# A change to a kernel

A Trainium2 kernel in raw Bass. Each change is traced through the code before it is run; then its result is given, and at the end why.

## The inputs

The reference program's inputs, by name, type and shape:

~~~text
x: float32 [8, 1024, 128]
adj: int32 [1024, 1024]
L0_gnn_Wq: float32 [128, 128]
L0_gnn_bq: float32 [128]
L0_gnn_Wk: float32 [128, 128]
L0_gnn_bk: float32 [128]
L0_gnn_Wv: float32 [128, 128]
L0_gnn_bv: float32 [128]
L0_gnn_Wo: float32 [128, 128]
L0_gnn_bo: float32 [128]
L0_gnn_gamma: float32 [128]
L0_gnn_beta: float32 [128]
L1_gnn_W: float32 [4, 128, 32]
L1_gnn_a: float32 [4, 64]
L2_gnn_W: float32 [8, 128, 16]
L2_gnn_a_src: float32 [8, 16]
L2_gnn_a_dst: float32 [8, 16]
L2_gnn_beta_tilde: float32 []
L2_gnn_W_out: float32 [128, 128]
L3_gnn_W1: float32 [128, 128]
L3_gnn_W2: float32 [128, 128]
L3_gnn_W3: float32 [128, 128]
~~~

## The kernel

This version passes the check below. Parts that the changes do not touch are left out, as marked.

~~~python
from contextlib import ExitStack
import concourse.bass as bass
from concourse import mybir
F32 = mybir.dt.float32
F32R = mybir.dt.float32r
BF16 = mybir.dt.bfloat16
I32 = mybir.dt.int32
F8 = mybir.dt.float8e4
ALU = mybir.AluOpType
ACT = mybir.ActivationFunctionType
AX = mybir.AxisListType
RMAX = bass.bass_isa.ReduceOp.max
RADD = bass.bass_isa.ReduceOp.add
P = 128
B, N, F = 8, 1024, 128
T = N // P
HALF = 512
# ... lines 18 to 45 left out
        self.prior = sb("prior", [P, 1], F32)
# ... lines 47 to 55 left out
class Norm:
# ... lines 57 to 67 left out
    def dve_moments(self, eng, n):
# ... lines 69 to 74 left out
        eng.tensor_scalar(c.minus_mean[:, :], c.moments[:, :, 0], -1.0, None, ALU.mult)
        eng.tensor_scalar(c.var_eps[:, :], c.moments[:, :, 1], EPS, None, ALU.add).then_inc(self.var_done, 1)
    def pool_rstd(self, eng, n):
# ... lines 78 to 81 left out
        eng.tensor_tensor(c.offset[:, :], c.minus_mean[:, :], c.rstd[:, :], ALU.mult).then_inc(self.offset_done, 1)
# ... lines 83 to 98 left out
def wait_apart(c, eng, sem, value):
    eng.wait_ge(sem, value)
    eng.sem_inc(c.passed, 1)
# ... lines 102 to 115 left out
def project_rows(eng, out, w, h_t):
    for i in range(2):
        ins = eng.matmul(out[:, i * HALF:(i + 1) * HALF], w, h_t[:, i * HALF:(i + 1) * HALF],
                         start=True, stop=True)
    return ins
def layer0(c, x_in, adj_t, w):
    nc = c.nc
    H, DH = 4, F // 4
    STEPS = 2 * T
    COPIES = 4
# ... lines 126 to 131 stand in the diff
        sb = lambda name, shape, dt=F32: c.sb(name, shape, dt, ctx)
        bound = sb("bound", [P, len(CLIPPED), N])
        lost = sb("lost", [P, len(MASKED), N], F8)
        minus = sb("minus", [P, P], BF16)
        chunk = sb("chunk", [P, T, HALF])
        pick = sb("pick", [P, 48])
        inv_all = sb("inv_all", [P, 2, 2, HALF])
        wq, wk, wv, wo = (sb(k, [P, F]) for k in ("wq", "wk", "wv", "wo"))
        bq, bk, bv = sb("bq", [P, 1]), sb("bk", [P, 1]), sb("bv", [P, 1])
        gamma, beta = (sb(k, [P, F]) for k in ("gamma", "beta"))
        const3, ones3 = sb("const3", [3, F], BF16), sb("ones3", [3, P], BF16)
        square, norm, widest = (sb(k, [P, 12]) for k in ("square", "norm", "widest"))
        pr = sb("pr", [P, 8])
        split = sb("split", [P, 2, N], F32R)
        qs = [sb(f"qs{i}", [P, H, N], F32R) for i in range(2)]
        ks = [sb(f"ks{i}", [P, H, N], F32R) for i in range(2)]
        v = [sb(f"v{i}", [P, T, F]) for i in range(2)]
        w_add, a_add = v[1][:, 0:2, :], v[1][:, 2:6, :]
        e = sb("e", [P, 4, 2, HALF])
# ... lines 151 to 157 stand in the diff
        ctx_sb = sb("ctx_sb", [P, 2, 2, HALF])
        late = sb("late", [P, 4, F])
        u = c.h_t[:, 0:HALF].rearrange("p (t f) -> p t f", t=4)
        stats2, moments2 = sb("stats2", [P, 4, 6]), sb("moments2", [P, 4, 2])
        var2, rstd2, minus_mean2, offset2 = (sb(k, [P, 4]) for k in ("var2", "rstd2", "minus_mean2", "offset2"))
        s_ps = c.ps("s_ps", [P, 2, 2, HALF], ctx)
        ctx_ps = c.ps("ctx_ps", [P, HALF], ctx)
        sum_bank = c.ps("sum_ps", [P, HALF], ctx)
        sum_ps = sum_bank[:, 0:QUARTER]
# ... lines 167 to 172 left out
        bounded, consts = c.sem("bounded"), c.sem("consts")
# ... lines 174 to 177 left out
        s_ready, exp_done, p_ready, pv_done = (c.sem(k) for k in ("s_ready", "exp_done", "p_ready", "pv_done"))
        summed, inverted, inv_stored, chunk_copied, pair_weighed, added, ctx_ready = (
            c.sem(k) for k in ("summed", "inverted", "inv_stored", "chunk_copied", "pair_weighed", "added", "ctx_ready"))
        inv_loaded = [c.sem("inv_loaded_a"), c.sem("inv_loaded_b")]
        o_projected, u_ready = c.sem("o_projected"), c.sem("u_ready")
        stats2_done, moments2_done, var2_done, rstd2_done, offset2_done, u_normed, u_scaled, x_shifted, x_updated = (
            c.sem(k) for k in ("stats2_done", "moments2_done", "var2_done", "rstd2_done", "offset2_done", "u_normed",
                               "u_scaled", "x_shifted", "x_updated0"))
        add_loaded, wa_steps, prior_steps, prior_ready = (
# ... lines 187 to 193 stand in the diff
                sp.dma_start(c.x[:, b, :, :], x_in[b].rearrange("(t p) f -> p t f", p=P)).then_inc(done, 16)
            load_x(0, x_loaded[0])
            for dst, name in ((wq, "wq_t"), (wk, "wk_t"), (wv, "wv_t"), (bq, "bq"), (bk, "bk")):
                sp.dma_start(dst[:, :], w[name]).then_inc(loaded, 16)
            for t in range(T):
                sp.dma_start(adj_in[t // 4][:, t % 4, :], adj_t[t * P:(t + 1) * P, :]).then_inc(adj_loaded[t // 4], 16)
            for dst, name in ((wo, "wo_t"), (bv, "bv")):
                sp.dma_start(dst[:, :], w[name]).then_inc(late_loaded, 16)
            sp.dma_start(const[:, 1, :], w["bo"]).then_inc(late_loaded, 16)
            for dst, name in ((gamma, "gamma"), (beta, "beta")):
                sp.dma_start(dst[:, :], w[name].partition_broadcast(P)).then_inc(late_loaded, 16)
            for n in HEADS:
                sp.dma_start(w_add[:, n - 1, :], w[f"w_{n}"]).then_inc(add_loaded, 16)
                for k in range(2):
                    sp.dma_start(a_add[:, 2 * (n - 1) + k, :],
                                 w[f"a_{n}"][k * F:(k + 1) * F].partition_broadcast(P)).then_inc(add_loaded, 16)
            sp.dma_start(pr[:, 0:1], w["beta_tilde"].partition_broadcast(P)).then_inc(add_loaded, 16)
            load_x(1, x_loaded[1])
            def stack(n, par, dst, parts, split_done, stacked):
                sp.wait_ge(split_done, n + 1)
                for copy in range(COPIES):
                    for h in range(H):
                        sp.dma_start(dst[par][copy * DH:(copy + 1) * DH, h, :].bitcast(F32),
                                     split[h * DH:(h + 1) * DH, parts[copy], :].bitcast(F32)).then_inc(stacked, 16)
            def stack_q(n, par):
                stack(n, par, qs, (0, 0, 1, 1), q_split, q_stacked)
            def stack_k(n, par):
                stack(n, par, ks, (0, 1, 0, 1), k_split, k_stacked)
# ... lines 222 to 243 stand in the diff
                        load_x(n, x_loaded[2])
                    sp.wait_ge(const_steps, 6)
# ... lines 246 to 265 stand in the diff
            pool.memset(c.ident[:, :], 0.0).then_inc(consts, 1)
            pool.memset(c.ones[:, :], 1.0)
            pool.memset(c.mhalf[:, :], -0.5)
            pool.wait_ge(consts, 1)
            pool.affine_select(out=c.ident[:, :], in_=c.ident[:, :], compare_op=ALU.not_equal, fill=1.0, base=0,
                               pattern=[[-1, P]], channel_multiplier=1).then_inc(consts, 1)
# ... lines 272 to 278 stand in the diff
                pool.partition_all_reduce(norm[:, :], square[:, :], P, RADD).then_inc(wa_steps, 1)
            def rstd_out(b, half):
                m = 2 * b + half
                pool.wait_ge(var2_done, m + 1)
                pool.tensor_tensor(rstd2[:, :], var2[:, :], c.mhalf[:, 0:4], ALU.pow).then_inc(rstd2_done, 1)
                pool.wait_ge(rstd2_done, m + 1)
                pool.tensor_tensor(offset2[:, :], minus_mean2[:, :], rstd2[:, :], ALU.mult).then_inc(offset2_done, 1)
            def stage(b, par, first, more):
                if more and not first:
                    wait_apart(c, pool, nm.h_ready, nm.upto(b - 1))
                    pool.tensor_copy(late[:, :, :], c.h[:, 1 - par, 4:8, :]).then_inc(late_ready, 1)
                if more:
# ... lines 291 to 299 left out
        def _(pe):
# ... lines 301 to 303 left out
            pe.wait_ge(consts, 4)
            def turn(n, par):
                if not (isinstance(n, int) and n == 0):
# ... lines 307 to 324 left out
            def scores(b, par, i, hp):
                half, jt = divmod(i, T)
                pe.wait_ge(exp_done, 32 * b + 2 * i + hp + 1)
                for j in range(2):
                    ins = pe.matmul(s_ps[:, hp, j, :], ks[par][:, 2 * hp + j, jt * P:(jt + 1) * P],
                                    qs[par][:, 2 * hp + j, half * HALF:(half + 1) * HALF], start=True,
                                    stop=jt not in MASKED)
                    if jt in MASKED:
                        ins = pe.matmul(s_ps[:, hp, j, :], minus[:, :],
                                        lost[:, MASKED.index(jt), half * HALF:(half + 1) * HALF], start=False, stop=True)
                ins.then_inc(s_ready, 1)
# ... lines 336 to 349 stand in the diff
                pe.wait_ge(chunk_copied, 16 * b + i + 1)
                for h in range(H):
                    ins = pe.matmul(ctx_ps[h * DH:(h + 1) * DH, :], v[par][:, i % T, h * DH:(h + 1) * DH],
                                    e[:, 2 * (i % 2) + h // 2, h % 2, :], start=True, stop=True,
                                    tile_position=(0, h * DH))
                ins.then_inc(pv_done, 1)
            def output(b, half):
                m = 2 * b + half
# ... lines 358 to 361 left out
                for k in range(2):
                    for t in range(4):
                        ins = pe.matmul(aux_t[:, t, :], ctx_sb[:, half, k, t * P:(t + 1) * P], wo[:, :], start=False,
# ... lines 365 to 369 left out
            def stage(b, par, first, more):
                n = b + 1
                if first:
                    stacks(b)
                    for hp in range(2):
                        scores(b, par, 0, hp)
                    pe.wait_ge(v_ready, b + 1)
                for i in range(STEPS):
                    before = (b, par, i - 1) if i >= 1 else (b - 1, 1 - par, STEPS - 1)
# ... lines 379 to 392 stand in the diff
                        output(b - 1, 0)
                    if more:
                        if i == 4:
                            turn(n, 1 - par)
                        elif i == 7:
                            q(n)
                        elif i == 9:
                            k(n)
                        elif i == 12:
                            vv(n)
                    if i == 14:
                        if more:
# ... lines 405 to 407 left out
            def tail():
                sums(B - 1, STEPS - 1)
                values(B - 1, 1, STEPS - 1)
# ... lines 411 to 414 left out
        def _(act):
# ... lines 416 to 419 left out
            def h_t(n):
                act.wait_ge(v_projected, n + 1)
                if not (isinstance(n, int) and n == 0):
# ... lines 423 to 435 left out
            def normed(b, half):
                m = 2 * b + half
# ... lines 438 to 454 left out
            def exps(b, i, hp):
                act.wait_ge(s_ready, 32 * b + 2 * i + hp + 65)
                if hp == 0:
                    act.wait_ge(pv_done, 16 * b + i + 1)
                act.activation(e[:, 2 * (i % 2) + hp, :, :], s_ps[:, hp, :, :], ACT.Exp,
                               scale=SCALE).then_inc(exp_done, 1)
            def copy_chunk(b, i):
                act.wait_ge(pv_done, 16 * b + i + 3)
                act.wait_ge(pair_weighed, 8 * b + i // 2 + 1)
                act.activation(chunk[:, i % T, :], ctx_ps[:, :], ACT.Copy).then_inc(chunk_copied, 1)
# ... lines 465 to 475 stand in the diff
                    elif i == 4 and not first:
                        normed(b - 1, 0)
                    if more:
                        if i == 3:
                            if not first:
                                act.wait_ge(u_ready, 2 * b + 1)
                                act.wait_ge(late_ready, b)
                            nm.act_h(act, n, 1 - par)
                        elif i == 6:
                            h_t(n)
                        elif i == 8:
                            q(n)
                        elif i == 11:
                            k(n)
                        elif i == 13:
                            v_out(n, 1 - par)
            def tail():
                copy_chunk(B - 1, STEPS - 2)
                copy_chunk(B - 1, STEPS - 1)
# ... lines 495 to 500 left out
        def _(dve):
            dve.sem_inc(u_ready, 2)
            dve.sem_inc(x_updated, 2)
            dve.sem_inc(pair_weighed, 4)
            dve.wait_ge(loaded, 80)
            dve.wait_ge(consts, 4)
            def const_rows():
                dve.wait_ge(const_steps, 1)
                total, rest, tail_part = (const[:, k, :] for k in range(3))
                dve.scalar_tensor_tensor(out=total, in0=sum_bank[0:1, 0:F], scalar=float(T), in1=rest, op0=ALU.mult,
# ... lines 511 to 519 left out
            def additive_weights():
                dve.wait_ge(add_loaded, 16 * 7)
                for n in HEADS:
                    for k in range(2):
                        a = a_add[:, 2 * (n - 1) + k, :]
                        dve.tensor_tensor(a, a, w_add[:, n - 1, :], ALU.mult)
                dve.memset(pr[:, 5:6], 1e-6)
                dve.tensor_scalar(pr[:, 1:2], pr[:, 0:1], -1.0, None, ALU.mult).then_inc(wa_steps, 1)
# ... lines 528 to 533 left out
                for at, n in ((0, 1), (4, 2)):
                    d = c.wa[n][:, 1, :]
                    ins = dve.tensor_tensor(square[:, at:at + HEADS[n]], d, d, ALU.mult)
                ins.then_inc(wa_steps, 1)
            def finish_additive_weights():
# ... lines 539 to 544 left out
                dve.tensor_tensor(c.prior[:, :], pr[:, 7:8], pr[:, 6:7], ALU.mult)
                dve.tensor_scalar(c.wide[:, :], widest[:, 0:1], MAX_SPREAD ** 2 / (2 * F), None, ALU.is_gt)
            def bounds(part):
                dve.wait_ge(adj_loaded[part], 64)
                for t in range(4 * part, 4 * part + 4):
                    if t in MASKED:
                        ins = dve.tensor_scalar(lost[:, MASKED.index(t), :], adj_in[part][:, t % 4, :], 0, EDGE,
                                                ALU.is_equal, ALU.mult, saturate=False)
                    else:
                        ins = dve.tensor_scalar(bound[:, CLIPPED.index(t), :], adj_in[part][:, t % 4, :], 0, CLIP_HI,
                                                ALU.not_equal, ALU.mult)
# ... lines 556 to 564 left out
            def prepare(n, par):
# ... lines 566 to 568 left out
                dve.tensor_scalar(minus[:, :], c.ident[:, :], NEG, None, ALU.mult)
# ... lines 570 to 576 left out
                const_rows()
                finish_additive_weights()
            def clip(b, i, hp):
                half, jt = divmod(i, T)
                dve.wait_ge(exp_done, 32 * b + 2 * i + hp + 3)
                tile = e[:, 2 * (i % 2) + hp, :, :]
                if jt in MASKED:
                    dve.tensor_scalar(tile, tile, CLIP_LO, CLIP_HI, ALU.max, ALU.min).then_inc(p_ready, 1)
                    return
# ... lines 586 to 607 stand in the diff
            def residual(b, par, half, kept):
                m = 2 * b + half
                dve.wait_ge(o_projected, m + 1)
                if kept:
                    dve.wait_ge(late_ready, b + 1)
                dve.tensor_tensor(u[:, :, :], aux_t[:, 0:4, :], late[:, :, :] if kept else c.h[:, par, 4 * half:4 * half + 4, :],
                                  ALU.add).then_inc(u_ready, 1)
                dve.wait_ge(u_ready, m + 3)
                for t in range(4):
# ... lines 617 to 623 left out
                dve.tensor_scalar(minus_mean2[:, :], moments2[:, :, 0], -1.0, None, ALU.mult)
                dve.tensor_scalar(var2[:, :], moments2[:, :, 1], EPS, None, ALU.add).then_inc(var2_done, 1)
            def update(b, half):
                m = 2 * b + half
                all_rows = lambda t, k: t[:, :].unsqueeze(1).to_broadcast([P, k, F])
                xb, xh = c.x[:, b, :, :], c.x[:, b, 4 * half:4 * half + 4, :]
                if half == 0:
                    dve.tensor_tensor(xb, xb, all_rows(beta, T), ALU.add).then_inc(x_shifted, 1)
                dve.wait_ge(u_normed, m + 1)
                dve.tensor_tensor(u[:, :, :], u[:, :, :], all_rows(gamma, 4), ALU.mult).then_inc(u_scaled, 1)
                dve.wait_ge(u_scaled, m + 1)
                dve.wait_ge(x_shifted, b + 1)
                dve.tensor_tensor(xh, xh, u[:, :, :], ALU.add).then_inc(x_updated, 1)
                dve.wait_ge(x_updated, m + 3)
            def stage(b, par, first, more):
                n = b + 1
                if first:
                    dve.wait_ge(x_loaded[1], 16)
# ... lines 642 to 656 stand in the diff
                    if not first:
                        if i == 2:
                            residual(b - 1, 1 - par, 0, False)
                        elif i == 5:
                            update(b - 1, 0)
                        elif i == 14:
                            residual(b - 1, 1 - par, 1, more)
                    if more:
                        if i == 0:
                            nm.dve_stats(dve, n)
                        elif i == 1:
                            nm.dve_moments(dve, n)
                        elif i == 8:
                            low(n, q_hi, bq, q_split)
                        elif i == 11:
# ... lines 672 to 685 stand in the diff
class Shared:
    def __init__(self, c, ctx):
        sb = lambda name, shape, dt=F32: c.sb(name + "12", shape, dt, ctx)
        self.wh = sb("wh", [P, N])
        self.s_row = sb("s_row", [2 * HEADS[1], N])
        self.parts = [sb(f"parts{i}_", [P, T * 8 * 3 * 2 * 17]) for i in range(2)]
        self.s_all = sb("s_all", [P, 2, N])
        self.g = sb("g", [P, RING, T, N], F8)
        self.sums = [sb(f"sums{i}_", [P, T * 8 * 2 * 17]) for i in range(2)]
# ... lines 695 to 697 left out
        self.acc = c.ps("acc12", [P, 4, HALF], ctx)
        self.post = c.ps("post12", [P, 2, HALF], ctx)
        self.aux = c.ps("aux12", [P, N], ctx)
class Additive:
    def __init__(self, c, ctx, layer, shared, w, prev):
        self.c, self.layer, self.w, self.prev, self.after = c, layer, w, prev, None
        if prev:
            prev.after = self
        H = self.H = HEADS[layer]
        DH = self.DH = F // H
        W1 = self.W1 = DH + 1
# ... lines 709 to 723 left out
        self.inv = sb("inv", [P, H, T])
# ... lines 725 to 727 left out
        self.acc, self.post, self.aux = shared.acc, shared.post, shared.aux
# ... lines 729 to 735 left out
        self.s_dram = c.nc.dram_tensor("s_rows" + L, (2, H, N), F32, kind="Internal").ap()
# ... lines 737 to 756 left out
        self.combined, self.inverted, self.out_ready, self.x_updated = (
            sem(k) for k in ("combined", "inverted", "out_ready", "x_updated"))
# ... lines 759 to 767 left out
    def opens(self, b):
        return isinstance(b, int) and b == 0 and self.prev is not None
# ... lines 770 to 776 left out
    def sp_head(self, sp, b, par, h):
# ... lines 778 to 786 left out
        sp.dma_start(self.s_all[:, h % 2, :], self.s_dram[par, h, :].partition_broadcast(P)).then_inc(self.s_loaded[h % 2], 16)
# ... lines 788 to 802 left out
        c, H = self.c, self.H
# ... lines 804 to 808 left out
    def pe_rows(self, pe, n, par):
        pe.wait_ge(self.sd_ready, n + 1)
        for i in range(2):
            ins = pe.matmul(self.aux[0:self.H, i * HALF:(i + 1) * HALF], self.wa[:, 0, :],
                            self.c.h_t[:, i * HALF:(i + 1) * HALF], start=True, stop=True)
        ins.then_inc(self.row_projected, 1)
    def pe_bases(self, pe, b, par, its):
        H, W1 = self.H, self.W1
        for it in its:
            if self.opens(b) and it < 2:
                wait_apart(self.c, pe, self.prev.base_ready, T * B + it - 1)
            elif it >= 2 or not (isinstance(b, int) and b == 0):
                wait_apart(self.c, pe, self.base_ready, T * b + it - 1)
            for jt in range(T):
                ins = pe.matmul(self.post[:, it % 2, 0:H * 3 * W1].rearrange("p (h k c) -> p h k c", h=H, k=3),
                                self.c.edge[:, jt, it * P:(it + 1) * P], self.upper[par][:, jt, :, :, W1:2 * W1],
                                start=(jt == 0), stop=(jt == T - 1))
            ins.then_inc(self.base_summed, 1)
    def pe_head(self, pe, b, par, h, its):
# ... lines 828 to 831 left out
        for it in its:
# ... lines 833 to 838 left out
            for jt in range(T):
                ins = pe.matmul(self.acc[:, bank, o:o + self.NS], self.g[:, h % RING, jt, it * P:(it + 1) * P],
                                self.upper[par][:, jt, h, :, :].rearrange("p q c -> p (q c)"),
                                start=(jt == 0), stop=(jt == T - 1))
# ... lines 843 to 856 left out
    def act_wh(self, act, n, par):
# ... lines 858 to 860 left out
        elif not (isinstance(n, int) and n == 0):
# ... lines 862 to 871 left out
        prior = {"bias": self.c.prior[:, 0:1]} if self.layer == 2 else {}
        act.activation(self.keyf[:, :, :, 0], self.dz[:, :, :], ACT.Exp, **prior)
        act.activation(self.keyf[:, :, :, 1], self.dz[:, :, :], ACT.Exp, scale=0.2, **prior).then_inc(self.factors, 1)
    def act_ratios(self, act, n, par):
        if not (isinstance(n, int) and n < 2):
# ... lines 877 to 879 left out
    def act_head(self, act, b, par, h, tiles):
# ... lines 881 to 887 left out
        for jt in tiles:
            act.activation(self.g[:, h % RING, jt, :], self.s_all[:, h % 2, :], ACT.Relu,
                           bias=self.steep_d[par][:, jt, h:h + 1], scale=STEEP,
# ... lines 891 to 902 left out
    def dve_sd(self, dve, n, par):
# ... lines 904 to 910 left out
        dve.tensor_scalar(self.steep_d[par][:, :, :], sd[:, :, 1, :], STEEP, None, ALU.mult)
        dve.tensor_scalar(self.minus_d[par][:, :, :], sd[:, :, 1, :], -1.0, None, ALU.mult).then_inc(self.d_ready, 1)
    def dve_zs(self, dve, n, par):
        dve.wait_ge(self.top_ready, n + 1)
        if not (isinstance(n, int) and n == 0):
# ... lines 916 to 920 left out
        dve.tensor_scalar(self.z_ratio[:, :, :], self.z[:, :, :], -0.8, MAX_SPREAD, ALU.mult,
                          ALU.min).then_inc(self.z_parts, 1)
    def dve_weigh(self, dve, n, par):
# ... lines 924 to 927 left out
        for k in range(2):
            dve.tensor_tensor(to[:, :, k, 0:self.DH], self.wh.rearrange("p t h d -> p (t h) d"),
                              f[:, :, k:k + 1].to_broadcast([P, T * self.H, self.DH]), ALU.mult)
        dve.tensor_copy(to[:, :, :, self.DH], f).then_inc(self.vals_ready, 1)
# ... lines 932 to 937 left out
    def dve_edges(self, dve):
        dve.wait_ge(self.adj_loaded, 16 * T)
        for t in range(T):
            ins = dve.tensor_scalar(self.c.edge[:, t, :], self.adj_in[t], 0, EDGE, ALU.is_gt, ALU.mult, saturate=False)
        ins.then_inc(self.edge_ready, 1)
        dve.wait_ge(self.edge_ready, 1)
    def dve_head(self, dve, b, par, h):
# ... lines 945 to 950 left out
        for jt in range(self.SC, T):
            dve.tensor_scalar(self.g[:, h % RING, jt, :], self.s_all[:, h % 2, :], self.minus_d[par][:, jt, h:h + 1], EDGE,
                              ALU.is_gt, ALU.mult, saturate=False).then_inc(self.own_ready, 1)
        for half in range(2):
            if half == 0:
# ... lines 956 to 959 left out
            some = slice(MID * half, MID * half + MID)
# ... lines 961 to 963 left out
    def dve_sums(self, dve, b, par, h):
        READS, PER = self.READS, self.PER
        for k in range(READS):
            dve.wait_ge(self.acc_summed, READS * (self.H * b + h) + RING * READS + k + 1)
            dve.tensor_reduce(self.sums[par][:, h, PER * k:PER * k + PER, :, :].rearrange("p i k c -> p i (k c)"),
                              self.acc[:, (READS * h + k) % 4, 0:PER * self.NS].rearrange("p (i k c) -> p i c k", i=PER, k=3),
                              AX.X, ALU.add).then_inc(self.acc_read, 1)
    def dve_base(self, dve, b, its):
        H = self.H
# ... lines 973 to 977 left out
    def dve_combine(self, dve, b, par):
        H, DH = self.H, self.DH
# ... lines 980 to 985 left out
        dve.tensor_tensor(low, low, self.ratio[par][:, :, :].rearrange("p t h -> p h t").unsqueeze(3).to_broadcast(
            [P, H, T, self.W1]), ALU.mult).then_inc(self.combined, 1)
# ... lines 988 to 990 left out
        dve.reciprocal(self.inv[:, :, :], self.sums[par][:, :, :, 0, DH]).then_inc(self.inverted, 1)
        dve.wait_ge(self.inverted, b + 1)
        dve.tensor_tensor(self.out[:, :, :].rearrange("p t (h d) -> p h t d", h=H), self.sums[par][:, :, :, 0, 0:DH],
                          self.inv[:, :, :].unsqueeze(3).to_broadcast([P, H, T, DH]), ALU.mult).then_inc(self.out_ready, 1)
# ... lines 995 to 1010 left out
def ahead(a, b, par, k):
    if isinstance(b, int) and b + k >= B:
        return (a.after, b + k - B, (par + k) % 2) if a.after else None
    return a, b + k, (par + k) % 2
def behind(a, b, par):
    if isinstance(b, int) and b == 0:
# ... lines 1017 to 1029 left out
def additive_layers(c, w1, w2):
    nc = c.nc
    with ExitStack() as ctx:
# ... lines 1033 to 1037 left out
        def pieces(eng, slot, a, b, par, soon, later):
            for k, table in ((1, soon), (2, later)):
                at = ahead(a, b, par, k)
                if at:
                    for step in table[a.H].get(slot, ()):
                        step(at[0], eng, at[1], at[2])
        @block.sync
        def _(sp):
# ... lines 1046 to 1052 left out
            def stage(a, b, par):
                at = ahead(a, b, par, 1)
                for h in range(a.H):
                    if at and a.H == 8 and h == a.H - 1:
                        at[0].sp_rows(sp, at[1], at[2])
                    a.sp_head(sp, b, par, h)
                if at and a.H == 4:
                    at[0].sp_rows(sp, at[1], at[2])
            walk_both(sp, both, lambda: one.sp_rows(sp, 0, 0), stage, lambda: None)
        @block.gpsimd
        def _(pool):
# ... lines 1064 to 1068 left out
            def stage(a, b, par):
                at = ahead(a, b, par, 2)
                if at:
                    at[0].pool_rstd(pool, at[1])
                    at[0].pool_top(pool, at[1])
            walk_both(pool, both, prepare, stage, lambda: None)
        @block.tensor
        def _(pe):
# ... lines 1077 to 1091 left out
            def stage(a, b, par):
                table = opening if a is one and isinstance(b, int) and b == 0 else later
                before = behind(a, b, par)
                for h in range(a.H):
# ... lines 1096 to 1103 left out
                    if before and before[0] is two:
                        if h == 4:
                            pe.wait_ge(two.base_ready, T * (b + 1))
                            two.pe_out_turn(pe, before[1])
                        elif h == 6:
                            two.pe_out_project(pe, before[1])
# ... lines 1110 to 1114 left out
        def _(act):
# ... lines 1116 to 1131 left out
            def stage(a, b, par):
                before = behind(a, b, par)
                for h in range(a.H):
# ... lines 1135 to 1138 left out
                    if before and before[0] is one and h == 3:
                        one.act_neg_exp(act, before[1])
                    elif before and before[0] is two and h == 7:
                        two.act_out_t(act, before[1])
            walk_both(act, both, prepare, stage, lambda: two.act_out_t(act, B - 1))
        @block.vector
        def _(dve):
# ... lines 1146 to 1162 left out
            def next_head(a, b, par, h):
# ... lines 1164 to 1166 left out
                at = ahead(a, b, par, 1)
                if at:
                    at[0].dve_head(dve, at[1], at[2], 0)
            def stage(a, b, par):
                before = behind(a, b, par)
                if not before:
                    a.dve_head(dve, b, par, 0)
                for h in range(a.H):
# ... lines 1175 to 1177 left out
                    elif before:
                        before[0].dve_sums(dve, before[1], before[2], before[0].H - 1)
                        if before[0].H == 4:
                            before[0].dve_base(dve, before[1], (6, 7))
# ... lines 1182 to 1184 left out
                    elif h == 3:
                        a.dve_base(dve, b, (4, 5))
                    elif h == 4:
# ... lines 1188 to 1191 left out
                    if before and h == 1:
                        before[0].dve_combine(dve, before[1], before[2])
                    elif before and h == a.H - 1:
                        before[0].dve_update(dve, before[1])
# ... lines 1196 to 1201 left out
def additive_layer_wide(c, layer, w, sems):
    nc = c.nc
    H = HEADS[layer]
    DH = F // H
    STEPS = 5
# ... lines 1207 to 1209 left out
    with ExitStack() as ctx:
# ... lines 1211 to 1214 left out
        wh, sd = sb("wh", [P, T, H, DH]), sb("sd", [P, T, 2, H])
# ... lines 1216 to 1218 left out
        total, inv = sb("total", [P, 1]), sb("inv", [P, 1])
        out, neg = sb("out", [P, T, H, DH]), sb("neg", [P, T, F])
        t_ps = c.ps("t_ps" + L, [P, N], ctx)
        o_ps = c.ps("o_ps" + L, [P, HALF], ctx)
        aux = c.ps("aux" + L, [P, N], ctx)
        aux_t = aux[:, :].rearrange("p (t f) -> p t f", t=T)
        d_dram = nc.dram_tensor("d_rows" + L, (H, N), F32, kind="Internal").ap()
# ... lines 1226 to 1230 left out
        shaped, exp_done, turned, copied, pv_done, inverted, out_done = (sem() for _ in range(7))
# ... lines 1232 to 1266 left out
        def _(pe):
# ... lines 1268 to 1270 left out
            def graph(b, end):
                if not end:
# ... lines 1273 to 1282 left out
                    for i in range(2):
                        ins = pe.matmul(aux[0:H, i * HALF:(i + 1) * HALF], c.wa[layer][:, 1, :],
                                        c.h_t[:, i * HALF:(i + 1) * HALF], start=True, stop=True)
                    ins.then_inc(row_projected, 1)
                elif layer == 2:
# ... lines 1288 to 1307 left out
        def _(act):
            act.sem_inc(copied, 1)
            def graph(b, end):
# ... lines 1311 to 1319 left out
                elif layer == 1:
# ... lines 1321 to 1325 left out
            def tile(m, n, h, t):
                act.wait_ge(shaped, STEPS * m + STEPS)
# ... lines 1328 to 1334 left out
        def _(dve):
            dve.sem_inc(out_done, 1)
            dve.sem_inc(x_updated, 1)
            for i in range(T):
                dve.wait_ge(adj_loaded, 16 * (i + 1))
                dve.tensor_scalar(bias[:, i, :], adj_in[:, i % 2, :], 0, NEG, ALU.is_le, ALU.mult).then_inc(adj_used, 1)
# ... lines 1341 to 1364 left out
            def tile(m, n, h, t):
# ... lines 1366 to 1369 left out
                dve.wait_ge(shaped, STEPS * m + 1)
                dve.tensor_reduce(top[:, :], z[:, :], AX.X, ALU.max).then_inc(shaped, 1)
                dve.wait_ge(shaped, STEPS * m + 2)
# ... lines 1373 to 1375 left out
                dve.wait_ge(shaped, STEPS * m + 3)
                dve.scalar_tensor_tensor(out=z[:, :], in0=z[:, :], scalar=0.2, in1=z[:, :], op0=ALU.mult, op1=ALU.max)
                dve.scalar_tensor_tensor(out=leaky_top[:, :], in0=top[:, :], scalar=0.2, in1=top[:, :], op0=ALU.mult,
                                         op1=ALU.max).then_inc(shaped, 1)
                dve.wait_ge(shaped, STEPS * m + 4)
                if layer == 2:
                    dve.tensor_scalar(shift[:, :], leaky_top[:, :], -1.0, c.prior[:, 0:1], ALU.mult,
                                      ALU.add).then_inc(shaped, 1)
                else:
                    dve.tensor_scalar(shift[:, :], leaky_top[:, :], -1.0, None, ALU.mult).then_inc(shaped, 1)
                dve.wait_ge(pv_done, m + 2)
                dve.reciprocal(inv[:, :], total[:, :]).then_inc(inverted, 1)
                dve.wait_ge(inverted, m + 1)
                dve.tensor_scalar(out[:, t, bass.ds(h, 1), :], o_ps[:, 0:F].rearrange("p (h d) -> p h d", h=H)[:, bass.ds(h, 1), :],
                                  inv[:, 0:1], None, ALU.mult).then_inc(out_done, 1)
            graphs(dve, graph, tile)
def layer3(c, x_out, adj, w):
    nc = c.nc
    Q = 4
    with ExitStack() as ctx:
# ... lines 1396 to 1403 left out
        zt = sb("zt3", [P, 2, T, HALF])
        top, minus, shift = sb("top3", [P, 2]), sb("minus3", [P, 2]), sb("shift3", [P, 2])
        total, inv = sb("total3", [P, 2, Q]), sb("inv3", [P, 2, Q])
        o_sb = sb("o_sb3", [P, HALF])
        res = sb("res3", [P, Q, F])
        s_ps = c.ps("s3_ps", [P, N], ctx)
        t_ps = c.ps("t3_ps", [P, 2, HALF], ctx)
        o_ps = c.ps("o3_ps", [P, HALF], ctx)
# ... lines 1412 to 1422 left out
        o_copied, r_projected, inverted, res_ready, x_updated, stored = (
            sem(s) for s in ("o_copied", "r_projected", "inverted", "res_ready", "x_updated", "stored"))
        block = ctx.enter_context(nc.Block())
        @block.sync
        def _(sp):
# ... lines 1428 to 1436 left out
            def stage(b, par, first, more):
# ... lines 1438 to 1442 left out
        def _(pool):
            def stage(b, par, first, more):
                if more:
# ... lines 1446 to 1448 left out
        def _(pe):
            pe.wait_ge(loaded, 48)
            pe.matmul(o_ps[:, 0:F], w1_t[:, :], w2_t[:, :], start=True, stop=True).then_inc(w12_projected, 1)
            def turn(n, par):
                if not (isinstance(n, int) and n == 0):
                    pe.wait_ge(q_ready, n)
                nm.pe_turn(pe, n, par)
            def q_rows(n, par):
                if isinstance(n, int) and n == 0:
# ... lines 1458 to 1464 left out
            def scores(m, par, i):
                if not (isinstance(m, int) and m == 0):
                    pe.wait_ge(biased, m)
                for j in range(2):
                    ins = pe.matmul(s_ps[:, j * HALF:(j + 1) * HALF], q[par][:, i * P:(i + 1) * P],
                                    ht[par][:, j * HALF:(j + 1) * HALF], start=True, stop=True)
                ins.then_inc(s_ready, 1)
            def turn_weights(m, i):
                pe.wait_ge(exp_done, m + 1)
                if not (isinstance(m, int) and m == 0):
# ... lines 1475 to 1480 left out
            def values(k, quad, par, some):
                if some == 0:
                    pe.wait_ge(zt_low, Q * k + Q)
                    pe.wait_ge(zt_high, Q * k + Q)
                    if not (isinstance(k, int) and k == 0):
                        pe.wait_ge(o_copied, k)
                for t in range(4 * some, 4 * some + 4):
                    ins = pe.matmul(o_ps[:, :], c.h[:, par, t, :], zt[:, quad, t, :], start=(t == 0), stop=(t == T - 1))
                if some == 1:
                    ins.then_inc(o_ready, 1)
            def project(k):
                pe.wait_ge(o_copied, k + 1)
                if not (isinstance(k, int) and k == 0):
# ... lines 1494 to 1497 left out
            def step(b, par, i, first):
                m = T * b + i
                if i < T:
                    scores(m, par, i)
                if i in (1, 2) and not first:
                    values(2 * b - 1, 1, 1 - par, i - 1)
                elif i in (5, 6):
                    values(2 * b, 0, par, i - 5)
# ... lines 1506 to 1509 left out
                elif i == 7:
                    project(2 * b)
            def stage(b, par, first, more):
                pe.wait_ge(q_ready, b + 1)
                for i in range(T):
                    step(b, par, i, first)
                    if more and i in table:
                        table[i](b + 1, 1 - par)
            def tail():
                turn_weights(T * B - 1, (T + 1) % 2)
                for some in range(2):
                    values(2 * B - 1, 1, 1, some)
# ... lines 1522 to 1524 left out
        def _(act):
            act.wait_ge(w12_projected, 1)
            act.activation(w12[:, :], o_ps[:, 0:F], ACT.Copy).then_inc(w12_ready, 1)
            def h(n, par):
                if not (isinstance(n, int) and n < 2):
# ... lines 1530 to 1541 left out
            def exps(m, i):
                act.wait_ge(leaky, m + 1)
                act.wait_ge(shift_ready, m + 1)
                tile = z[:, i % 2, :]
                act.activation(tile, tile, ACT.Exp, bias=shift[:, i % 2:i % 2 + 1],
                               accum_out=total[:, i // Q, i % Q:i % Q + 1]).then_inc(exp_done, 1)
# ... lines 1548 to 1554 left out
            def scaled(k, quad):
                act.wait_ge(r_projected, k + 1)
                act.wait_ge(inverted, k + 1)
                if not (isinstance(k, int) and k == 0):
                    wait_apart(c, act, x_updated, k)
                for i in range(Q):
                    act.activation(res[:, i, :], r_ps[:, i, :], ACT.Relu,
                                   scale=inv[:, quad, i:i + 1]).then_inc(res_ready, 1)
            def step(b, i, first):
                m = T * b + i
                if i < T:
                    exps(m, i)
# ... lines 1567 to 1570 left out
                elif i == 6:
                    o_copy(2 * b)
                elif i == 3 and not first:
                    scaled(2 * b - 1, 1)
                elif i == 7:
                    scaled(2 * b, 0)
            def stage(b, par, first, more):
                for i in range(T):
                    step(b, i, first)
                    if more and i in table:
# ... lines 1581 to 1587 left out
        def _(dve):
# ... lines 1589 to 1591 left out
            def prepare(n, par):
                stats(n, par)
                for t in range(T):
                    dve.wait_ge(adj_loaded[t % 2], 16 * (t // 2 + 1))
                    dve.tensor_scalar(bias[:, t, :], adj_in[:, t % 2, :], 0, NEG, ALU.is_le,
                                      ALU.mult).then_inc(adj_used, 1)
                dve.wait_ge(adj_used, T)
            table = {0: stats}
            def mask(m, i):
# ... lines 1601 to 1605 left out
                dve.tensor_scalar(minus[:, a:a + 1], top[:, a:a + 1], -1.0, None, ALU.mult).then_inc(minus_ready, 1)
                dve.scalar_tensor_tensor(out=z[:, a, :], in0=z[:, a, :], scalar=0.2, in1=z[:, a, :], op0=ALU.mult,
                                         op1=ALU.max).then_inc(leaky, 1)
                dve.wait_ge(minus_ready, m + 1)
                dve.scalar_tensor_tensor(out=shift[:, a:a + 1], in0=top[:, a:a + 1], scalar=-0.2,
                                         in1=minus[:, a:a + 1], op0=ALU.mult, op1=ALU.min).then_inc(shift_ready, 1)
# ... lines 1612 to 1615 left out
            def invert(k, quad):
                dve.wait_ge(exp_done, Q * k + Q)
                dve.reciprocal(inv[:, quad, :], total[:, quad, :]).then_inc(inverted, 1)
# ... lines 1619 to 1622 left out
            def step(b, i, first):
# ... lines 1624 to 1628 left out
                if i == 1 and not first:
                    invert(2 * b - 1, 1)
                elif i == 5:
                    invert(2 * b, 0)
                if i == 4 and not first:
                    update(2 * b - 1, b - 1, 1)
                elif i == 0 and not first:
                    update(2 * b - 2, b - 1, 0)
            def stage(b, par, first, more):
                for i in range(T):
                    step(b, i, first)
                    if more and i in table:
                        table[i](b + 1, 1 - par)
            def tail():
                high_half(T * B - 1, T - 1)
                update(2 * B - 2, B - 1, 0)
                invert(2 * B - 1, 1)
# ... lines 1646 to 1686 left out
def kernel(**inputs):
# ... lines 1688 to 1693 left out
    args = {k[3:]: nc.dram_tensor(k, v.shape, _mybir.dt.from_np(v.dtype), kind="ExternalInput").ap()
            for k, v in arrays.items()}
    out = nc.dram_tensor("out_x", (B, N, F), F32, kind="ExternalOutput").ap()
    build(nc, args, out)
    return _run(nc, [arrays], core_ids=[0]).results[0]["out_x"]
~~~

## The check

Each version is built for the chip and then run in the instruction-level simulator with its race detector on. The run must end, and the outputs must be finite and agree with the reference within bounds. A version can fail by a data race, a semaphore race, a deadlock, NaN or inf, wrong values, a read of memory that it has not written, or a refusal by the build. The simulator fills memory that was never written with NaN and refuses most reads of bytes that still belong to an earlier tile. The race detector takes semaphore waits and drains, with what follows from them, as order. Queue order serves between TensorE's matmuls and transposes, except in the row-tile case below; on another engine it does not order a compute instruction's write after an earlier compute instruction's read, whatever the distance. It also counts as data races, when nothing orders them, two engines on one PSUM bank and 32-partition quadrant, reads included; two matmuls from different row tiles of one tiling mode into one bank and quadrant; and two Pool instructions in which different Q7 cores both read or both write the same 16 partitions, the cores being counted from each operand's start partition. A wait on an engine's compute instruction covers its earlier compute instructions. Most reads of SBUF or PSUM bytes last written under another tensor's name are refused, padding included.

## Change 1, to the kernel above

~~~diff
--- before.py
+++ after.py
@@ -126,6 +126,8 @@
     STACK = 16 * COPIES * H
     SCALE = float(DH) ** -0.5
     QUARTER = HALF // 2
+    GROUP = T // 2
+    FIRST_HALF, SECOND_HALF = (6, 8, 11, 13), (14, 0, 3, 5)
     MASKED = (1, 4, 7)
     CLIPPED = tuple(t for t in range(T) if t not in MASKED)
     with ExitStack() as ctx:
@@ -151,7 +153,7 @@
         adj_in = [chunk[:, :, :].rearrange("p (t a) n -> p t (a n)", t=4).bitcast(I32),
                   e[:, :, :, :].rearrange("p t a n -> p t (a n)").bitcast(I32)]
         inv = sb("inv", [P, QUARTER])
-        inv_dram = nc.dram_tensor("inv_rows", (2, H, T, HALF), F32, kind="Internal").ap()
+        inv_dram = nc.dram_tensor("inv_rows", (2, 2, H, DH, QUARTER), F32, kind="Internal").ap()
         weighed = sb("weighed", [P, 2, HALF])
         const = weighed[0:1, 0, 0:3 * F].rearrange("p (k f) -> p k f", k=3)
         const_parts = weighed[0:1, 1, :].bitcast(BF16)[:, 0:3 * F].rearrange("p (k f) -> p k f", k=3)
@@ -187,7 +189,9 @@
             c.sem(k) for k in ("add_loaded", "wa_steps", "prior_steps", "prior_ready"))
         block = ctx.enter_context(nc.Block())
         def pair_at(i):
-            return int(2 <= i <= 8), (i - 2) % T // 2
+            if i in FIRST_HALF:
+                return 0, FIRST_HALF.index(i)
+            return 1, SECOND_HALF.index(i)
         @block.sync
         def _(sp):
             def load_x(b, done):
@@ -222,22 +226,20 @@
             def prepare(n, par):
                 stack_q(n, par)
                 stack_k(n, par)
-            def store_inverses(b, half):
+            def inverses(b, half, group):
                 m = 2 * b + half
-                wait_apart(c, sp, inverted, m + 1)
-                for h in range(H):
-                    for q in range(2):
-                        sp.dma_start(inv_dram[half, h, :, q * QUARTER:(q + 1) * QUARTER],
-                                     inv[h * DH + q * T:h * DH + (q + 1) * T, :]).then_inc(inv_stored, 16)
-                wait_apart(c, sp, inv_stored, 128 * m + 128)
-            def load_inverses(b, half, pairs):
-                m = 2 * b + half
-                for p in pairs:
+                n = 2 * m + group
+                wait_apart(c, sp, inverted, n + 1)
+                sp.dma_start(inv_dram[half, group].rearrange("h r n -> (h r) n"), inv[:, :]).then_inc(inv_stored, 16)
+                wait_apart(c, sp, inv_stored, 16 * n + 16)
+                for p in (2 * group, 2 * group + 1):
                     wait_apart(c, sp, pair_weighed, 4 * m + p + 3)
+                    j = 2 * (p % 2)
                     for h in range(H):
-                        sp.dma_start(inv_all[h * DH:(h + 1) * DH, p % 2, :, :].rearrange("d j n -> d (j n)"),
-                                     inv_dram[half, h, 2 * p:2 * p + 2, :].rearrange("j n -> (j n)").partition_broadcast(
-                                         DH)).then_inc(inv_loaded[p % 2], 16)
+                        rows = inv_dram[half, group, h, 0:2 * GROUP, :].rearrange("(q j) n -> q j n", q=2)[:, j:j + 2, :]
+                        sp.dma_start(inv_all[h * DH:(h + 1) * DH, p % 2, :, :],
+                                     rows.rearrange("q j n -> q (j n)").partition_broadcast(DH)).then_inc(
+                                         inv_loaded[p % 2], 16)
             def stage(b, par, first, more):
                 if first:
                     for n in range(2, B):
@@ -246,20 +248,16 @@
                     for k in range(3):
                         sp.dma_start(const3[k:k + 1, :], const_parts[:, k, :]).then_inc(const_stored, 16)
                 else:
-                    store_inverses(b - 1, 1)
-                    load_inverses(b - 1, 1, range(4))
-                store_inverses(b, 0)
-                load_inverses(b, 0, (0, 1))
+                    inverses(b - 1, 1, 1)
+                inverses(b, 0, 0)
+                inverses(b, 0, 1)
                 if more:
                     wait_apart(c, sp, s_ready, 32 * b + 64)
                     stack_q(b + 1, 1 - par)
-                load_inverses(b, 0, (2,))
-                if more:
                     stack_k(b + 1, 1 - par)
-                load_inverses(b, 0, (3,))
+                inverses(b, 1, 0)
             def tail():
-                store_inverses(B - 1, 1)
-                load_inverses(B - 1, 1, range(4))
+                inverses(B - 1, 1, 1)
             walk(sp, prepare, stage, tail)
         @block.gpsimd
         def _(pool):
@@ -272,7 +270,7 @@
             pool.memset(pick[:, :], 0.0).then_inc(consts, 1)
             pool.memset(ones3[:, :], 1.0)
             pool.wait_ge(consts, 3)
-            pool.memset(pick[:, :].rearrange("p (a k) -> p a k", k=16)[:, :, 0:1], 1.0).then_inc(consts, 1)
+            pool.memset(pick[:, :].rearrange("p (a k) -> p a k", k=8)[:, :, 0:1], 1.0).then_inc(consts, 1)
             def prepare(n, par):
                 nm.pool_rstd(pool, n)
                 pool.wait_ge(wa_steps, 2)
@@ -336,14 +334,14 @@
             def sums(b, i):
                 half, jt = divmod(i, T)
                 pe.wait_ge(p_ready, 32 * b + 2 * i + 2)
-                if jt == 0 and not (isinstance(b, int) and b == 0 and half == 0):
-                    pe.wait_ge(inverted, 2 * b + half)
+                if jt % GROUP == 0 and not (isinstance(b, int) and b == 0 and i == 0):
+                    pe.wait_ge(inverted, 4 * b + i // GROUP)
                 for q in range(2):
                     for h in range(H):
-                        at = 16 - 8 * q - jt
+                        at = 16 - GROUP * q - jt % GROUP
                         ins = pe.matmul(sum_ps[h * DH:(h + 1) * DH, :], pick[:, at:at + DH],
                                         e[:, 2 * (i % 2) + h // 2, h % 2, q * QUARTER:(q + 1) * QUARTER],
-                                        start=(jt == 0 and q == 0), stop=(jt == T - 1 and q == 1),
+                                        start=(jt % GROUP == 0 and q == 0), stop=(jt % GROUP == GROUP - 1 and q == 1),
                                         tile_position=(0, h * DH))
                 ins.then_inc(summed, 1)
             def values(b, par, i):
@@ -379,14 +377,12 @@
                     after = (b, par, i + 1) if i + 1 < STEPS else (n, 1 - par, 0)
                     if not (first and i == 0):
                         sums(before[0], before[2])
+                        values(*before)
                     if more or i + 1 < STEPS:
                         if i + 1 == STEPS:
                             stacks(n)
-                        scores(*after, 0)
-                    if not (first and i == 0):
-                        values(*before)
-                    if more or i + 1 < STEPS:
-                        scores(*after, 1)
+                        for hp in range(2):
+                            scores(*after, hp)
                     if not first and i == 1:
                         if isinstance(b, int) and b == 1:
                             pe.wait_ge(const_stored, 48)
@@ -465,11 +461,11 @@
             def stage(b, par, first, more):
                 n = b + 1
                 for i in range(STEPS):
-                    exps(b, i, 0)
                     if i >= 2:
                         copy_chunk(b, i - 2)
                     elif not first:
                         copy_chunk(b - 1, i + STEPS - 2)
+                    exps(b, i, 0)
                     exps(b, i, 1)
                     if i == 0 and not (isinstance(b, int) and b < 2):
                         normed(b - 2, 1)
@@ -586,22 +582,23 @@
                 lim = bound[:, CLIPPED.index(jt), half * HALF:(half + 1) * HALF].unsqueeze(1).to_broadcast([P, 2, HALF])
                 dve.scalar_tensor_tensor(out=tile, in0=tile, scalar=CLIP_LO, in1=lim, op0=ALU.max,
                                          op1=ALU.min).then_inc(p_ready, 1)
-            def invert(b, half):
-                m = 2 * b + half
-                dve.wait_ge(summed, 8 * m + 8)
-                if not (isinstance(m, int) and m == 0):
-                    dve.wait_ge(inv_stored, 128 * m)
+            def invert(b, half, group):
+                n = 4 * b + 2 * half + group
+                dve.wait_ge(summed, GROUP * n + GROUP)
+                if not (isinstance(n, int) and n == 0):
+                    dve.wait_ge(inv_stored, 16 * n)
                 dve.reciprocal(inv[:, :], sum_ps).then_inc(inverted, 1)
             def weigh(b, i):
                 half, p = pair_at(i)
-                m = 2 * b + half - (0 if i >= 10 else 2)
+                m = 2 * b + half - (0 if i >= 6 else 2)
                 dve.wait_ge(inv_loaded[p % 2], 64 * (2 * m + p // 2 + 1))
                 dve.wait_ge(chunk_copied, 8 * m + 2 * p + 3)
                 if p > 1:
                     dve.wait_ge(added, 2 * m + p - 1)
                 acc = ctx_sb[:, half, :, :]
-                dve.tensor_tensor(weighed[:, :, :] if p else acc, chunk[:, 2 * p:2 * p + 2, :], inv_all[:, p % 2, :, :],
-                                  ALU.mult).then_inc(pair_weighed, 1)
+                by_quarter = lambda t: t.rearrange("p j (q n) -> p q j n", q=2)
+                dve.tensor_tensor(by_quarter(weighed[:, :, :] if p else acc), by_quarter(chunk[:, 2 * p:2 * p + 2, :]),
+                                  inv_all[:, p % 2, :, :].rearrange("p q (j n) -> p q j n", j=2), ALU.mult).then_inc(pair_weighed, 1)
                 if p:
                     dve.wait_ge(pair_weighed, 4 * m + p + 5)
                     dve.tensor_tensor(acc, acc, weighed[:, :, :], ALU.add).then_inc(added if p < 3 else ctx_ready, 1)
@@ -642,15 +639,17 @@
                 elif isinstance(b, int) and b == 1:
                     dve.wait_ge(x_loaded[2], 16 * (B - 2))
                 for i in range(STEPS):
-                    if first and i == 10:
+                    if first and i == 6:
                         dve.wait_ge(const_stored, 48)
-                    if i % 2 == 0 and not (first and i < 10):
+                    if i in FIRST_HALF or i in SECOND_HALF and not (first and i < 6):
                         weigh(b, i)
                     clip(b, i, 0)
                     if i == 8:
-                        invert(b, 0)
+                        invert(b, 0, 1)
+                    elif i in (4, 12):
+                        invert(b, i // T, 0)
                     elif i == 0 and not first:
-                        invert(b - 1, 1)
+                        invert(b - 1, 1, 1)
                     clip(b, i, 1)
                     if i == 1 and not (isinstance(b, int) and b < 2):
                         update(b - 2, 1)
@@ -672,14 +671,12 @@
                             low(n, k_hi, bk, k_split)
             def tail():
                 weigh(B, 0)
-                invert(B - 1, 1)
+                invert(B - 1, 1, 1)
                 update(B - 2, 1)
                 residual(B - 1, 1, 0, False)
-                weigh(B, 2)
-                weigh(B, 4)
+                weigh(B, 3)
+                weigh(B, 5)
                 update(B - 1, 0)
-                weigh(B, 6)
-                weigh(B, 8)
                 residual(B - 1, 1, 1, False)
                 update(B - 1, 1)
             walk(dve, prepare, stage, tail)
~~~

### Trace

1. Hunks in order.
 - 126: adds `GROUP`=4, `FIRST_HALF`=(6,8,11,13), `SECOND_HALF`=(14,0,3,5).
 - 151: `inv_dram` becomes (2,2,H,DH,QUARTER) = (2,2,4,32,256).
 - 187: `pair_at` uses the tuples.
 - 222: one `inverses` replaces store and load; `inv_stored` counts 16 per group.
 - 246: SP stage order.
 - 272: `pick` ones at stride 8.
 - 336: `sums` closes a group every four steps.
 - 379: PE runs values before both scores.
 - 465: ACT copies a chunk before its exps.
 - 586: `invert`, `weigh`.
 - 642, 672: DVE schedule and tail.

2. `pick` is [P,48]. Stride 8 puts ones at columns 0, 8, 16, 24, 32, 40. In `sums`, at = 16 - 4q - r with r in 0..3, so at runs 9..16, and the slice is [at, at+32). Ones fall at output rows 8k - at. For q=0, r=0: at=16, rows 0, 8, 16, 24. For q=1, r=3: at=9, columns 16, 24, 32, 40 give rows 7, 15, 23, 31. So row 4q+r holds the sum, replicated in four row groups. All 32 rows get a value: `reciprocal` has no zero rows. The memset view "p (a k)" with k=8 divides 48. Good.

3. `start` on jt%4==0 and q==0 for each h. Each h is a different column tile, hence a different quadrant, so each clears its own bits; q=1 adds onto the same columns 0..255. Good. The prior read is covered by `pe.wait_ge(inverted, 4*b + i//4)`: i=4 of b=0 waits 1, i=8 waits 2, b=1 i=0 waits 4. `inverted` rises once per group. Fits. Other users of `sum_bank`, such as `const_rows` at start, stand in lines left out and ran before the first sums.

4. DVE invert n=4b+2half+group waits `summed` 4n+4. Is the sum issued early enough? PE at step i issues sums(i-1), needing p_ready for step i-1. At DVE step i=4, after clip(b,4,0), invert(b,0,0) waits summed 4, that is sums(3), issued in PE step 4 needing p_ready 32b+8, clips of step 3. Done earlier. i=8: group 1, sums(7). i=12: `invert(b, 1, 0)`, i//T=1, sums 11. i=0: sums 15. Good. PE's sums(4) waits inverted 1, at DVE step 4 before clip(4,1), and sums(4) needs that clip anyway. No cycle. At most `inv_stored` 16n needs SP to have stored group n-1.

5. SP: `inverses` stores the full inv [128,256] to `inv_dram[half, group]` rearranged "h r n -> (h r) n": 4*32=128 rows. Row r of head h. Load reads `inv_dram[half, group, h, 0:8, :]`, "(q j) n" with q=2 gives j=4 per q, rows 4q+j; slice j:j+2 for j=2*(p%2). Group g pairs p=2g, 2g+1, tiles 2p, 2p+1: tile index within group is 2(p%2)+{0,1}. Right. rows shape (2, 2, 256), then "q j n -> q (j n)" (contiguous, since j stride 256) shape (2,512), broadcast to [32,2,512]. Destination `inv_all[h*DH.., p%2, :, :]` is [32,2,512]. Matches. Sliced then grouped (j n) strides 256 and 1 merge. `partition_broadcast` on 2-D was used on 1-D before (`w["bq"]`-like rows are 1-D); whether it takes 2-D is not printed, and the weights' broadcast rows are 1-D. It ordinarily prepends a [0,n] dim.

6. Index in `weigh`: inv_all[p%2] [P, q, 512] rearranged "p q (j n) -> p q j n" j=2: [P,2,2,256]. chunk[:,2p:2p+2,:] [P,2 j,512] rearranged "p j (q n) -> p q j n": [P,2,2,256]. Output `weighed` similarly. Permuted dims, four dims including partition; three free dims for tensor_tensor. Do they merge? The chunk: q stride 256, j stride 512, n 1: three free dims. The DVE page says `s3s3d3_tt` carries three 3-D patterns and the ISA's tensor layout is 4-D. Does "3-D" count the partition? `dve_combine` uses a tensor_tensor with `[P, H, T, W1]` broadcast, and `out` with [P,H,T,DH], three free dims. So three free dims pass.

7. Inverse load counts: each pair gives 4 loads of 16 = 64 on inv_loaded[p%2]. `weigh` waits 64*(2m + p//2 + 1). m=0: p=0 64, p=2 128. Good. `pair_weighed` starts at 4. SP waits 4m+p+3 for pair p: p=0,m=0: 3; met by the increments. Slot p%2 was last read by weigh of pair index 4m+p-2, whose increment lifts the count to 4+4m+p-1 = 4m+p+3. Exact.

8. DVE schedule. i=6,8,11,13: half 0 pairs 0..3, m=2b. i=14: half 1 p=0, m=2b+1. i=0,3,5 of the next stage: m=2b+1-2. With b the later stage, m = previous half 1. Right. Python: `i in FIRST_HALF or (i in SECOND_HALF and not (first and i<6))`: fine.
 `weigh` at i=6 waits chunk_copied 8m+3. chunk_copied: initial increments: PE values waits 16b+i+1, with i=0 wanting 1; DVE wait 8m+2p+3 for chunks 2p, 2p+1 done → initial 1 (8m+2p+2 chunks + 1). ACT copies chunk i-2 at step i: chunks 0,1 by ACT step 3. Fine by 6. i=13 p=3 waits chunks 6,7, copied at ACT step 9. i=14, p=0 half 1: chunks 8,9 at ACT step 11. i=0: p=1 chunks 10,11 at 13. i=3: p=2 chunks 12,13, ACT step 15. i=5: p=3 chunks 14,15, next step 1. Good.

9. Chunk reuse: `copy_chunk(b,i)` waits pair_weighed 8b+i//2+1. chunk slot i%8; chunk 8 (pair index 4) needs weigh of pair 0: 4+1=5; 8b+5 matches. Chunk 8 is copied at ACT step 10; pair 0 weighed at DVE step 6. Chunk 10 at ACT step 12, pair 1 at DVE step 8. Chunk 12 at ACT step 14, needs pair 2, DVE step 11. Chunk 14 at ACT step 0 next (before exps(0)), needs pair 3, DVE 13. Chunk 0 of the next stage at ACT step 2, needs pair 4, DVE 14. Chunk 2 at ACT step 4, needs pair 5, DVE step 0. Chunk 4 at step 6, pair 6 at DVE 3. Chunk 6 at step 8, pair 7 at DVE 5. DVE step i clip waits exp_done 32b+2i+hp+3. Initial exp_done 2: scores waits 32b+2i+hp+1 for the previous exp of the bank. exps(i) precede clip(i). DVE weigh at 13 needs ACT up to exps(12); fine.

10. PE order: values(i-1) before scores(i+1). values(i-1) waits chunk_copied 16b+(i-1)+1 = chunk i-2 copied; ctx_ps is a single bank. ACT step i starts with copy_chunk(i-2), which waits pv_done 16b+i+1 (arg i-2, +3), i.e. values(i-2) with initial pv 2. PE step i: sums(i-1), values(i-1) needs copy(i-2) from ACT step i, needing values(i-2) from PE step i-1. p_ready for i-1 needs exps(i-1). Fine. exps(b,i,0) waits s_ready for scores(i), issued PE step i-1, and pv_done 16b+i+1 = values(i-2) with initial 2: 16b+i-1 values, yes, frees e slot i%2. But the sums also read e: sums(i-2) precede values(i-2) on PE; now sums and values are both before, as before. OK.

11. SP order: stage(b): inverses(b-1,1,1), (b,0,0), (b,0,1), stack n, then inverses(b,1,0). inverses(b-1,1,1): waits inverted 4b, DVE step 0; its pairs 2 and 3 wait pair_weighed of pairs 0 and 1 of that half: DVE i=14 and i=0. At i=0 weigh precedes invert. Weigh i=14 needs inverses(b,1,0), issued by SP after the stacks. The stacks wait `s_ready` 32b+64 and q_split n+1, k_split n+1. q_split is written by low at DVE i=8, k_split at DVE i=11 (line after `elif i == 11`: `low(n, k_hi...)`, at a later i?). The printed table shows q at 8, then `elif i == 11`, with `low(n, k_hi, bk, k_split)` in lines at 672. It must precede DVE i=14: weigh(14) needs SP past stack_k, which needs k_split n+1. ACT's k(n) is at i=11 and PE's k(n) at i=9; DVE's split sits at i=11 or i=13 or thereabouts, and the if-chain runs after weigh(i).

12. Test that as a deadlock. If DVE's k low stood at i=14 or later, weigh(14) would wait for ever. The order in the DVE chain: low q at 8 = ACT q at 8; `elif i == 11` would be low k = ACT k at 11. The lines between 11 and tail are printed: `elif i == 11:` is at 671, and the next line is where the diff's hunk at 672 begins, with `low(n, k_hi, bk, k_split)`. So low k is at 11, before 14.

13. The s_ready wait: 32b+64 with initial 64 by ACT wait 32b+2i+hp+65: 32b+64 scores of all earlier stages done. So it is the earlier stage's scores, freeing qs[1-par]. Met early.

14. SP inverses(b,0,1) waits pair_weighed for pairs 0,1 (DVE 6, 8) and precedes the stacks; group 1 inverted at i=8. No block before i=11. Last: inverses(b,1,0) loads p=0 and 1 waiting pair_weighed of pairs 2 and 3, DVE 11 and 13; inverted 4b+3 at DVE 12. weigh(14) follows. Good. The scores(n,0) need stacks: PE step 15, after. But stacks now follow all four pair loads of half 0.

15. Overwrite of inv_dram[half,group]: the next write is one graph later. inverses(b+1,0,0) stores while old loads of (b,0,0): weighing waited on them, but SP's order needs a wait: SP waits pair_weighed of later pairs, whose DVE waits covered inv_loaded. inverses(b+1,0,0) follows inverses(b,1,1) which waited pair_weighed 4m+6 for p=3, covering these loads. Store of inv: the DVE overwrite waits 16n. Closed.

16. `inv_all` by DVE: SP writes into slot after pair_weighed. Const rows: `weighed` aliases const; first stage weigh for p=1 writes `weighed` at i=8, while `first and i==6` waits const_stored 48. p=0 writes acc. Closed. Acc [half] at p=0: PE `output` of the previous graph must have read ctx_sb; half 0 written at i=6, output(b-1,0) at PE i=1 region; half 1 at i=14, `output(b-1,1)` lines partly left out. The old half-0 first pair ran at i=10 (old pair_at(10) gives half 1, p=0: int(2<=10<=8)=0, half 0, p 0), the old half-1 first at i=2. So writes to half 0 come at i=6 instead of 10, half 1 at i=14 instead of the next i=2.

17. What orders output(b-1,·) reads before weigh? residual(b-1,0) at DVE i=2 waits o_projected 2(b-1)+1, before i=6: closed for half 0. Half 1: residual(b-1,1) at i=14 runs after weigh(14), since weigh stands at the loop head. The printed PE stage places `output(b - 1, 0)` at i==1 and `turn`, `q`, `k`, `vv` at 4, 7, 9, 12. The only unprinted part of that body is under `if i == 14:`, so `output(b - 1, 1)`, needed by the residual at DVE step 14, sits there.

18. Is the write of weigh(b,14) ordered after that read? Take b=1. `weigh(1,14)` has m=3, p=0, and writes `ctx_sb[:, 1]` directly. Its waits are inv_loaded[0] ≥ 64*7 = 448 and chunk_copied ≥ 27. The first follows SP's inverted wait and pair_weighed of DVE steps 11 and 13; the second is ACT's chunk 9 at step 11. The latest clip before it, (13,1), waits on exps(13), which rest on scores(13) from PE step 12. None rests on PE step 14. `output(0,1)` reads `ctx_sb[:, 1, k, ...]` as lhsT at PE step 14, after sums(13), which itself needs clip(13,1), issued directly before weigh(1,14). So the multiply and the matmuls are unordered, and the multiply would often land first. `residual(0,1)`, which waits o_projected 2, comes later in the same DVE step. Before the change half 1's p=0 ran at i=2 of the next stage, behind that residual.

19. Weighing: the remaining counts, shapes and slots agree. The fault found is an unordered overwrite of `ctx_sb` half 1 against TensorE's read, on every non-first stage. The detector should report it before any output comparison. The forecast is a data race; wrong values would be the underlying effect.

Verdict before the run: it fails with a data race (chance of passing: 8 in 100).

### Result

The version failed with a data race.

~~~text
RaceCondition: Single-core race (core 0)
WRITE(ctx_sb) without proper synchronization with prior op READ(ctx_sb) which is PE instruction #608, but this WRITE is only synchronized with PE instructions through #562.
Prior Instruction I-1749 :  PE Matmult out=[dt.float32@aux0_set:[[1024, 128], [1, 128]]] in=[dt.float32@wo_set:[[128, 128], [1, 128]], dt.float32@ctx_sb_set+1024:[[2048, 128], [1, 128]]] start_tensor_calc=False stop_tensor_calc=False tile_size=(128, 128) tile_position=(0, 0) 
Current Instruction I-5371 : DVE TensorTensor wait:S[chunk_copied]>=27 out=[dt.float32@ctx_sb_set+1024:[[2048, 128], [256, 2], [512, 2], [1, 256]]] in=[dt.float32@chunk_set:[[4096, 128], [256, 2], [512, 2], [1, 256]], dt.float32@inv_all_set:[[2048, 128], [1, 1024]]] op=AluOpType.mult  update:S[pair_weighed]++1
~~~

## Trying a fix

Step 18 found this fault. The message's write is `weigh(1, 14)`, with `chunk_copied` at 27; its target `ctx_sb_set+1024` is half 1. PE #608 is a matmul of `output(0, 1)`, beyond the covered #562. The repair needs `o_projected` at 2b before that write; half 0 already has it.

~~~diff
--- before.py
+++ after.py
@@ -642,4 +642,6 @@
                     if first and i == 6:
                         dve.wait_ge(const_stored, 48)
+                    if i == 14 and not first:
+                        dve.wait_ge(o_projected, 2 * b)
                     if i in FIRST_HALF or i in SECOND_HALF and not (first and i < 6):
                         weigh(b, i)
~~~

`residual(b - 1, ..., 1, ...)` already waits for this count in the same step, so the number fits every later stage. The risk is a cycle: TensorE's step 14 needs clips through step 13, chunk 12 and the exps of step 14, none of which needs the held multiply. The left-out waits around `output` likely need nothing later either. A second race in a later stage or the tail could still show. Chance of passing: 80 in 100.

The patched version passed the check.

The patched version passed, so the wait stands before the write and no cycle formed in the run; it was not run on a chip. It cures the fault. It gives up the overlap of the step-14 multiply and clips with the projection. "half 0 already has it" is false as a count: `residual(b - 1, 1 - par, 0, False)` waits for 2b - 1, which is the count that half 0 needs. The forecast guessed at the left-out waits around `output`. The increments of `o_projected` also stand on left-out lines; the wait printed in `residual` and the pass bear out the count 2b.

## Why change 1 failed

A compute write to a reused buffer needs a wait or an explicit drain, with what follows from them, that covers the previous graph's last read. Before the change, half 1's first multiply ran at step 2 of the next stage, behind the `o_projected` wait of `residual`. The Trainium skill's architecture page says engines run in parallel, ordered only by semaphores, and calls unsynchronised access to the same memory a real hazard: the old projection could read the new graph's values.

The trace in hindsight. The trace's forecast was right, and by the reported cause: step 18 decided it, with 448 and 27 recounted correctly. Step 18's "pair_weighed of DVE steps 11 and 13" is false: `inv_loaded[0]` at 448 comes from pair 0, whose SP wait is 4·3 + 0 + 3 = 15, DVE step 11; the step-13 wait serves pair 1. Step 16's "old pair_at(10) gives half 1" is false: it gives half 0, as its own next words show. Step 5's "`w["bq"]`-like rows" is a wrong example: `bq` is loaded without a broadcast. Step 3's "stand in lines left out" is false in part: the read of `sum_bank` by `const_rows` is printed, as `in0=sum_bank[0:1, 0:F]`. Step 5's doubt about the 2-D broadcast and step 6's about three free dims are settled: the build accepted both, and the patched version, which keeps both, passed. Step 17 placed `output(b - 1, 1)` on left-out lines; the message fits it.

To carry over. When a write to a reused buffer moves earlier, or a read of it moves later, in a software pipeline, find the wait that covers the previous pass's last read and check that it still comes before the write on the writing engine, even within one step.
